# A change to a kernel

A Trainium2 kernel in raw Bass. Each change is traced through the code before it is run; then its result is given, and at the end why.

## The inputs

From the reference program:

~~~python
kernel_name = 'mk_xattn_seq_d2_seqx_r8_f318a0'
~~~

The reference program's inputs, by name, type and shape:

~~~text
x: float32 [64, 64, 128]
ctx_1024: float32 [64, 64, 128]
mask_BxS2_ik0: int32 [64, 64]
L0_xattn_w_qkv: float32 [128, 384]
L0_xattn_b_qkv: float32 [384]
L0_xattn_w_ckv: float32 [128, 256]
L0_xattn_b_ckv: float32 [256]
L0_xattn_g1: float32 [128]
L0_xattn_be1: float32 [128]
L0_xattn_g2: float32 [128]
L0_xattn_be2: float32 [128]
L0_xattn_gf: float32 [128]
L0_xattn_bf: float32 [128]
L0_xattn_w1: float32 [128, 512]
L0_xattn_b1: float32 [512]
L0_xattn_w2: float32 [512, 128]
L0_xattn_b2: float32 [128]
L1_xattn_ln_w: float32 [128]
L1_xattn_ln_b: float32 [128]
L1_xattn_wq: float32 [128, 128]
L1_xattn_bq: float32 [128]
L1_xattn_wk: float32 [128, 128]
L1_xattn_bk: float32 [128]
L1_xattn_wv: float32 [128, 128]
L1_xattn_bv: float32 [128]
L1_xattn_wo: float32 [128, 128]
L1_xattn_bo: float32 [128]
~~~

## The kernel

This version passes the check below. Parts that the changes do not touch are left out, as marked.

~~~python
from collections import namedtuple
from contextlib import ExitStack
import concourse.bass as bass
from concourse import mybir
ALU = mybir.AluOpType
ACT = mybir.ActivationFunctionType
AX_X = mybir.AxisListType.X
F32 = mybir.dt.float32
F16 = mybir.dt.float16
BF16 = mybir.dt.bfloat16
I32 = mybir.dt.int32
P = 128
B, T, D = 64, 64, 128
H, DH, F = 16, 8, 512
CB = 8
CHUNKS = B // CB
TOK = CB * T
TILES = TOK // P
FC = F // P
PARTS = 2
TERMS = 3
HALVES = 2
HR = P // HALVES
PAIRS = H // 2
A2 = PAIRS // HALVES
ROWS = TERMS * 2 * DH
VW = 16
TOPS = 32
# ... lines 29 to 31 left out
N_VEC = 12 + FC
KEYMASK = 32768.0
Q_HIGH, Q_LOW = slice(0, 2), slice(2, 3)
K_HIGH, K_LOW = slice(0, 3, 2), slice(1, 2)
SLOTS = 12
# ... lines 37 to 48 stand in the diff
        for _place, _rel in enumerate(_at):
            for _c in due(_rel, _s):
                UNIT[_s] = Unit(_layer, _c, _place, len(UNIT) + 1)
def units(s):
    return sum(a <= s for a in UNIT)
# ... lines 54 to 67 stand in the diff
        SIDES.append(("nat", _s))
    for _rel in BACK_AT:
        for _c in due(_rel, _s):
            SIDES.append(("back", _s))
def side_number(what, s):
    return SIDES.index((what, s)) + 1
C_ID = 0
CW = P
C_IDB, C_EQ, C_HK, C_OK, C_HQ = 0, P, 2 * P, 2 * P + T, 3 * P + T
CWB = C_HQ + P
C_S0 = 0
C_S1 = PAIRS * P
CWS = 2 * PAIRS * P
# ... lines 81 to 99 left out
def xattn_program(nc, io, consts, out):
    ctx = ExitStack()
    with ctx:
        def sb(name, shape, dt=F32):
            return ctx.enter_context(nc.sbuf_tensor(name, shape, dt))
        def many(n, name, shape, dt=F32):
            return [sb(f"{name}{m}", shape, dt) for m in range(n)]
        def sem(name):
            return ctx.enter_context(nc.semaphore(name))
        def sems(what, names):
            return {n: sem(f"{what}_{n}") for n in names}
        w_qkv = sb("w_qkv", [P, 3 * D])
        w_ckv = sb("w_ckv", [P, 2 * D])
# ... lines 113 to 115 left out
        vectors = sb("vectors", [N_VEC, P])
        cols = sb("cols", [P, N_VEC])
        (G1, BE1, GF, BF, LW, LB, BQ0, BK0, BKC, BQ1, BK1, BV1) = range(12)
# ... lines 119 to 121 left out
        row_b2 = sb("row_b2", [P, D])
        row_bv0 = sb("row_bv0", [P, D])
        row_bo = sb("row_bo", [P, D])
        half = sb("half", [P, TILES])
        cst = sb("cst", [P, CW + CWB])
        cstb = sb("cstb", [P, CWB], BF16)
        spread = sb("spread", [P, CWS], BF16)
        identity = cst[:, C_ID:C_ID + P]
        identity_b = cstb[:, C_IDB:C_IDB + P]
        eye_query = cstb[:, C_EQ:C_EQ + P]
        hide_key = cstb[:, C_HK:C_HK + T]
# ... lines 133 to 139 stand in the diff
        q_part = sb("q_part", [P, PARTS, TOK], F16)
        q1_part = sb("q1_part", [P, PARTS, TOK], F16)
        k_part = sb("k_part", [P, PARTS, CB, 2, T], F16)
        k1_part = sb("k1_part", [P, PARTS, TOK], F16)
        q_stack = many(2, "q_stack", [P, A2, 2, TOK], F16)
        k_stack = many(2, "k_stack", [P, A2, CB, 2 * T], F16)
        q1_stack = many(2, "q1_stack", [P, A2, 2, TOK], F16)
        k1_stack = many(2, "k1_stack", [P, A2, TOK], F16)
        v0 = many(2, "v0", [P, CB, H, VW])
        v1 = many(2, "v1", [P, TILES, H, 2, VW])
        probs = many(2, "probs", [P, H, T])
        top = many(3, "top", [P, TOPS // 2])
# ... lines 152 to 155 left out
        x1 = many(2, "x1", [P, TILES, D])
        normed_f = sb("normed_f", [P, TILES, D])
        normed_ft = sb("normed_ft", [P, TOK])
        hidden = sb("hidden", [P, FC, TOK])
        x2 = many(3, "x2", [P, TILES, D])
        normed_2 = sb("normed_2", [P, TILES, D])
# ... lines 162 to 168 left out
        NORMS = ("x", "x1", "x1_again", "x2")
        stat6 = {n: sb(f"stat6_{n}", [P, TILES, 6]) for n in NORMS}
        mean_var = {n: sb(f"mean_var_{n}", [P, TILES, 2]) for n in NORMS}
        var_eps = {n: sb(f"var_eps_{n}", [P, TILES]) for n in NORMS}
        rstd = {n: sb(f"rstd_{n}", [P, TILES]) for n in NORMS}
        w_nat = k1_full
        spread_in = hidden
        query = ctx.enter_context(nc.psum_tensor("query", [P, HALVES, 512], F32))
        key = ctx.enter_context(nc.psum_tensor("key", [P, HALVES, 512], F32))
        dense_bank = [ctx.enter_context(nc.psum_tensor(f"dense{n}", [P, 512], F32)) for n in (0, 1)]
        side = ctx.enter_context(nc.psum_tensor("side", [P, 512], F32))
        mixed = ctx.enter_context(nc.psum_tensor("mixed", [P, 512], F32))
        turned = mixed[:, 256:256 + P // 2].bitcast(BF16)
# ... lines 182 to 188 stand in the diff
        s_cols = sem("s_cols")
        s_cols_read = sem("s_cols_read")
        s_wt = sem("s_wt")
        s_wt_read = sem("s_wt_read")
        s_cast = sem("s_cast")
        s_clear_dve = sem("s_clear_dve")
        s_clear_pool = sem("s_clear_pool")
        s_half = sem("s_half")
        s_x = sem("s_x")
        s_ctx = sem("s_ctx")
        s_mask = sem("s_mask")
        s_out = sem("s_out")
        s_step = sem("s_step")
        s_done = sems("s_done", JOB_AT)
        s_read = sems("s_read", JOB_AT)
        s_high = sems("s_high", STACKS + ("k_ctx",))
        s_k1_low = sem("s_k1_low")
        s_store = sems("s_store", STACKS)
        s_fill = sems("s_fill", STACKS)
        s_var = sems("s_var", NORMS)
        s_rstd = sems("s_rstd", NORMS)
        s_norm = sems("s_norm", NORMS)
        s_scores_q = sem("s_scores_q")
        s_taken = sem("s_taken")
        s_top = sem("s_top")
        s_turned = sem("s_turned")
        s_row = sem("s_row")
        s_scores_k = sem("s_scores_k")
        s_probs = sem("s_probs")
        s_mixed = sem("s_mixed")
        s_o_t = sem("s_o_t")
        s_side = sem("s_side")
        s_side_read = sem("s_side_read")
        s_x1 = sem("s_x1")
        s_gain = sem("s_gain")
        s_offset = sem("s_offset")
        s_x1_b2 = sem("s_x1_b2")
        s_x2_bo = sem("s_x2_bo")
        s_x2 = sem("s_x2")
        s_keep = sem("s_keep")
        s_mask_row = sem("s_mask_row")
        tokens = lambda a: a.rearrange("(c t b) q d -> c (b q) t d", c=CHUNKS, b=2)
        x_d, ctx_d, out_d = tokens(io["x"]), tokens(io["ctx_1024"]), tokens(out)
# ... lines 232 to 235 left out
        col_of = [("L0_xattn_g1", 0), ("L0_xattn_be1", 0), ("L0_xattn_gf", 0), ("L0_xattn_bf", 0),
                  ("L1_xattn_ln_w", 0), ("L1_xattn_ln_b", 0), ("L0_xattn_b_qkv", 0),
                  ("L0_xattn_b_qkv", D), ("L0_xattn_b_ckv", 0), ("L1_xattn_bq", 0),
                  ("L1_xattn_bk", 0), ("L1_xattn_bv", 0)]
# ... lines 240 to 246 stand in the diff
                       for n, w in enumerate(("wq", "wk", "wv", "wo"))]
# ... lines 248 to 263 stand in the diff
                sp.wait_ge(s_high[name], c + 1)
                sp.dma_start(scratch[name][:, at], src).then_inc(s_store[name], 16)
            def store_low(name, c, at, src, made):
                sp.wait_ge(made, c + 1)
                sp.dma_start(scratch[name][:, at], src).then_inc(s_store[name], 16)
            def twice(a):
                return a.unsqueeze(1).broadcast_to([P, 2, TOK])
            def rows_of(name, h):
                return scratch[name].rearrange("(a h r) t x -> h (r t) a x", a=A2, h=HALVES)[h]
            def fill_keys(name, c, stack, first):
                sp.wait_ge(s_store[name], 32 * (c + 1))
                for h in range(HALVES):
                    at = HR * h + first
                    sp.dma_start(stack[at:at + ROWS], rows_of(name, h)).then_inc(s_fill[name], 16)
            def fill_queries(name, c, stack, first):
                sp.wait_ge(s_store[name], 32 * (c + 1))
                for h in range(HALVES):
                    for s in (0, 1):
                        n = ROWS // 2
# ... lines 283 to 295 stand in the diff
                    flat = k_part[:].rearrange("p h b s k -> p h (b s k)")
# ... lines 297 to 318 stand in the diff
                for c in due(39, s):
# ... lines 320 to 329 stand in the diff
                        sp.wait_ge(s_scores_k, last_unit(1, c - 2))
                    sp.wait_ge(s_mask_row, c + 1)
                    sp.dma_start(k1_stack[c % 2][0:P:HR], mask_row[0:2].unsqueeze(1).broadcast_to(
                        [2, A2, TOK])).then_inc(s_fill["k1"], 16)
                    store_high("k1", c, K_HIGH, twice(k1_part[:, 0]))
                    store_low("k1", c, K_LOW, k1_part[:, 1:2], s_k1_low)
                    fill_keys("k1", c, k1_stack[c % 2], 1)
                for c in due(20, s):
                    if c > 0:
                        sp.wait_ge(s_fill["q1"], 64 * c)
                    store_high("q1", c, Q_HIGH, twice(q1_part[:, 0]))
                    store_low("q1", c, Q_LOW, q1_part[:, 1:2], s_read["q1"])
                    if c == 0:
                        sp.wait_ge(s_clear_pool, N_POOL_CLEARS)
                    if c >= 2:
                        sp.wait_ge(s_scores_k, last_unit(1, c - 2))
                    fill_queries("q1", c, q1_stack[c % 2], 1)
                for c in due(9, s):
                    if c > 0:
                        sp.wait_ge(s_keep, c)
                        sp.wait_ge(s_mask_row, c)
                    sp.dma_start(mask_in[:], across(mask_d[c])).then_inc(s_mask, 16)
            sp.wait_ge(s_out, 16 * CHUNKS)
        @block.gpsimd
# ... lines 354 to 393 stand in the diff
                        pool.wait_ge(s_read["k1"], c)
                        pool.wait_ge(s_fill["k1"], 48 * c)
# ... lines 396 to 413 stand in the diff
                act.wait_ge(s_scores_k, u.number)
                nc.scalar.activation(probs[u.number % 2][:].rearrange("p h q -> p (h q)"),
                                     key[:].rearrange("p h x -> p (h x)"), ACT.Exp, scale=SCALE).then_inc(s_probs, 1)
            def copy_rows(u):
                act.wait_ge(s_turned, u.number)
                nc.scalar.copy(top_row[u.number % 2][:], turned).then_inc(s_row, 1)
            def copy_mixed(s, u):
# ... lines 421 to 424 left out
                if u.layer == 0:
                    dst = o_t[:, :, s % 2, :].rearrange("p (s a) q -> p a s q", s=2)
                    src = mixed[:, 0:256].rearrange("p (a s q) -> p a s q", a=2, s=2)
                else:
                    dst = o_t[:, :, s % 2, :]
                    src = mixed[:, 0:256].rearrange("p (g q) -> p g q", g=4)
                nc.scalar.copy(dst, src).then_inc(s_o_t, 1)
            def mix(c, n, s):
                act.wait_ge(s_side, side_number("back", s))
                if c > 0:
                    act.wait_ge(s_done["out"], c)
                at = 2 * P * n
                nc.scalar.activation(
                    mix_t[:, at:at + 2 * P].rearrange("p (t s q) -> p s t q", t=2, s=2),
                    side[:, 0:2 * P].rearrange("p (s t q) -> p s t q", s=2, t=2), ACT.Identity,
                    bias=cols[:, BV1:BV1 + 1]).then_inc(s_side_read, 1)
            def job(name, c):
                act.wait_ge(s_done[name], c + 1)
                return dense_bank[BANK[name, c]]
            def high(name, dst, src, bias):
                nc.scalar.activation(dst, src, ACT.Identity, bias=cols[:, bias:bias + 1]).then_inc(s_high[name], 1)
            def scaled(name, c, dst, gain, offset):
                nc.scalar.activation(dst[:], job(name, c)[:], ACT.Identity, scale=cols[:, gain:gain + 1],
                                     bias=cols[:, offset:offset + 1]).then_inc(s_read[name], 1)
            def by_batch(a):
                return a[:].rearrange("p (b k) -> p b k", k=T)
            def dense(s):
                for c in job_due("ctx_t", s, "b"):
# ... lines 453 to 458 stand in the diff
                    high("k_ctx", k_part[:, 0, :, 1, :], by_batch(job("k_ctx", c)), BKC)
                for c in job_due("x_t", s, "b"):
                    if c > 0:
                        act.wait_ge(s_done["v0b"], c)
                    scaled("x_t", c, normed_t, G1, BE1)
                for c in job_due("k0", s, "b"):
                    high("k", k_part[:, 0, :, 0, :], by_batch(job("k0", c)), BK0)
                for c in job_due("q0", s, "b"):
# ... lines 467 to 477 stand in the diff
                        nc.scalar.activation(hidden[:, f, :], job(f"w1_{f}", c)[:], ACT.Gelu,
                                             bias=cols[:, B1 + f:B1 + f + 1]).then_inc(s_read[f"w1_{f}"], 1)
                for c in job_due("k1", s, "b"):
                    act.wait_ge(s_read["k1"], c + 1)
                    if c > 0:
                        act.wait_ge(s_store["k1"], 32 * c)
                    nc.scalar.copy(k1_part[:, 0], k1_full[:]).then_inc(s_high["k1"], 1)
                for c in job_due("v1", s, "b"):
                    if c == 0:
                        act.wait_ge(s_clear_pool, N_POOL_CLEARS)
                    if c >= 2:
                        act.wait_ge(s_mixed, last_unit(1, c - 2))
                    src = job("v1", c)[:].rearrange("p (t h d) -> p t h d", t=TILES, d=DH)
                    for n in (0, 1):
# ... lines 492 to 515 stand in the diff
                    copy_mixed(s, UNIT[s])
# ... lines 517 to 523 stand in the diff
        def _(pe):
            started = []
            def open_job(name, c):
                assert ORDER[len(started)] == (name, c)
                started.append((name, c))
                if len(started) > 2:
                    old, old_c = ORDER[len(started) - 3]
                    pe.wait_ge(s_read[old], old_c + 1)
                return dense_bank[BANK[name, c]]
            def transposes(name, c, src):
                b = open_job(name, c)
                for n in range(TILES):
                    ins = nc.tensor.transpose(b[:, n * P:(n + 1) * P], src[:, n, :], identity)
                ins.then_inc(s_done[name], 1)
            def product(name, c, w, src):
                b = open_job(name, c)
                nc.tensor.matmul(b[:], w, src[:], start=True, stop=True).then_inc(s_done[name], 1)
            def by_tokens(name, c, src_t, w):
# ... lines 542 to 545 left out
                ins.then_inc(s_done[name], 1)
            def values_of_0(name, c, first):
                b = open_job(name, c)
                for n in range(4):
                    at = slice((first + n) * T, (first + n + 1) * T)
# ... lines 551 to 554 left out
                ins.then_inc(s_done[name], 1)
            def down(name, c, tiles):
                b = open_job(name, c)
                for n in tiles:
                    for f in range(FC):
                        ins = nc.tensor.matmul(b[:, n * D:(n + 1) * D], hidden[:, f, n * P:(n + 1) * P], w2[:, f, :],
                                               start=(f == 0), stop=(f == FC - 1))
                ins.then_inc(s_done[name], 1)
# ... lines 563 to 569 stand in the diff
                    pe.wait_ge(s_read["ctx_t"], c + 1)
                    product("k_ctx", c, w_ckv[:, 0:D], ctx_t[c % 3])
                for c in job_due("x_t", s, where):
                    pe.wait_ge(s_norm["x"], c + 1)
                    transposes("x_t", c, normed)
                for c in job_due("k0", s, where):
                    if c == 0:
                        pe.wait_ge(s_w_qkv, 16)
                    pe.wait_ge(s_read["x_t"], c + 1)
# ... lines 579 to 585 left out
                for c in job_due("f_t", s, where):
                    pe.wait_ge(s_norm["x1_again"], c + 1)
                    transposes("f_t", c, normed_f)
                for f in range(FC):
                    for c in job_due(f"w1_{f}", s, where):
                        pe.wait_ge(s_read["f_t"], c + 1)
                        product(f"w1_{f}", c, w1[:, f * P:(f + 1) * P], normed_ft)
                for c in job_due("w2a", s, where):
                    pe.wait_ge(s_read["w1_3"], c + 1)
# ... lines 595 to 601 left out
                for c in job_due("x2_t", s, where):
                    pe.wait_ge(s_norm["x2"], c + 1)
                    transposes("x2_t", c, normed_2)
                for c in job_due("q1", s, where):
                    pe.wait_ge(s_read["x2_t"], c + 1)
                    product("q1", c, w_t[:, 0, :], normed_2t)
                for c in job_due("out", s, where):
                    pe.wait_ge(s_side_read, side_number("back", SLOTS * c + BACK_AT[1]))
                    by_tokens("out", c, mix_t, w_t[:, 3, :])
            def by_query(u):
# ... lines 612 to 621 left out
                if u.layer == 0:
                    for h in range(HALVES):
                        rows = slice(HR * h, HR * h + HR)
# ... lines 625 to 628 left out
                    for a in range(A2):
                        for n in (0, 1):
                            for h in range(HALVES):
                                rows = slice(HR * h, HR * h + ROWS)
# ... lines 633 to 636 left out
                else:
                    for a in range(A2):
                        for n in (0, 1):
                            at = slice((2 * b + n) * T, (2 * b + n + 1) * T)
                            for m in (0, 1):
                                for h in range(HALVES):
                                    rows = slice(HR * h, HR * h + ROWS + 1)
# ... lines 644 to 649 left out
            def by_key(u):
# ... lines 651 to 653 left out
                if u.layer == 0:
                    for h in range(HALVES):
                        rows = slice(HR * h, HR * h + HR)
# ... lines 657 to 659 left out
                    for a in range(A2):
                        for h in range(HALVES):
                            rows = slice(HR * h, HR * h + ROWS)
# ... lines 663 to 666 left out
                for a in range(A2):
                    for h in range(HALVES):
                        rows = slice(HR * h, HR * h + ROWS)
                        at = (C_S1 if u.layer else C_S0) + P * (A2 * h + a)
# ... lines 671 to 673 left out
                if u.layer == 1:
                    for a in range(A2):
                        for n in (0, 1):
                            at = slice((2 * b + n) * T, (2 * b + n + 1) * T)
                            for h in range(HALVES):
                                rows = slice(HR * h, HR * h + ROWS + 1)
# ... lines 680 to 684 left out
            def values(s, u):
                c, b = u.chunk, u.place
                if b == 0:
                    pe.wait_ge(s_read["v1" if u.layer else "v0b"], c + 1)
# ... lines 689 to 693 left out
                if u.layer == 0:
                    for p in range(PAIRS):
                        j, a = p % 4, p // 4
                        at = 2 * (A2 * (p % HALVES) + p // HALVES)
# ... lines 698 to 701 left out
                else:
                    for h in range(H):
                        j, g = h % 4, h // 4
                        at = 2 * (A2 * (h // 2 % HALVES) + h // 2 // HALVES) + h % 2
# ... lines 706 to 717 left out
            def side_free(what, s):
                if side_number(what, s) > 1:
                    pe.wait_ge(s_side_read, side_number(what, s) - 1)
            def to_tokens(s):
                pe.wait_ge(s_o_t, units(s - 1))
                side_free("nat", s)
                for n in range(4):
                    ins = nc.tensor.transpose(side[:, n * P:(n + 1) * P], o_t[:, n].rearrange("p b q -> p (b q)"),
                                              identity)
                ins.then_inc(s_side, 1)
            def to_features(s):
                side_free("back", s)
# ... lines 730 to 740 stand in the diff
                    by_query(UNIT[s + 3])
                if ("nat", s) in SIDES:
                    to_tokens(s)
# ... lines 744 to 747 left out
                    by_key(UNIT[s + 1])
                if s in UNIT:
                    values(s, UNIT[s])
# ... lines 751 to 757 stand in the diff
                    ins.then_inc(s_wt, 1)
                    pe.wait_ge(s_wt_read, 1)
            assert started == ORDER
        @block.vector
        def _(dve):
# ... lines 763 to 767 left out
            def job(name, c):
                dve.wait_ge(s_done[name], c + 1)
                return dense_bank[BANK[name, c]]
            def flat(a):
                return a[:].rearrange("p t d -> p (t d)")
            def stats(name, src, tiles):
                for t in tiles:
                    ins = nc.vector.bn_stats(stat6[name][:, t, :], src[:, t, :])
                step(ins)
                for t in tiles:
                    ins = nc.vector.bn_aggr(mean_var[name][:, t, :], stat6[name][:, t, :])
                step(ins)
# ... lines 780 to 785 stand in the diff
                                               op1=ALU.subtract).then_inc(s_read[name], 1)
            def by_batch(a):
                return a[:].rearrange("p (b k) -> p b k", k=T)
            def take_top(u):
# ... lines 790 to 796 left out
                nc.vector.tensor_tensor(halves[:, :, 0], maxima, halves[:, :, 1], ALU.subtract).then_inc(s_top, 1)
            def normalize(s, u):
                c = u.chunk
                dve.wait_ge(s_side, side_number("nat", s))
                if u.layer == 0:
# ... lines 802 to 806 left out
                    for n in (0, 1):
                        num = nat[:, n].rearrange("p (a w) -> p a w", w=32)[:, :, VW * n:VW * n + DH]
                        ins = nc.vector.tensor_tensor(
                            o_nat[:, 0, :].rearrange("p (a s d) -> p a s d", s=2, d=DH)[:, :, n, :], num,
                            rden[:, 8 * n:8 * n + 8].unsqueeze(2).broadcast_to([P, PAIRS, DH]), ALU.mult)
                    ins.then_inc(s_side_read, 1)
                    dve.wait_ge(s_side_read, side_number("nat", s))
# ... lines 814 to 821 stand in the diff
                    both = rden[:].rearrange("p (h s) -> p h s", s=2)
                    step(nc.vector.reciprocal(both, nat[:, :, :, DH]))
                    for n in (0, 1):
                        ins = nc.vector.tensor_tensor(
                            o_nat[:, n, :].rearrange("p (h d) -> p h d", d=DH), nat[:, :, n, 0:DH],
                            both[:, :, n].unsqueeze(2).broadcast_to([P, H, DH]), ALU.mult)
                    ins.then_inc(s_side_read, 1)
            def add_x1(name, c, first):
                ins = nc.vector.tensor_tensor(flat(x2[c % 3])[:, first:first + TOK // 2],
                                              job(name, c)[:, first:first + TOK // 2],
# ... lines 832 to 843 stand in the diff
                    low("k0", "k", c, k_part[:, 1, :, 0, :], by_batch(job("k0", c)), BK0, k_part[:, 0, :, 0, :])
                for c in job_due("q0", s, "b"):
                    low("q0", "q", c, q_part[:, 1], job("q0", c)[:], BQ0, q_part[:, 0])
                for name, first in (("v0a", 0), ("v0b", 4)):
                    for c in job_due(name, s, "b"):
                        if c == 0:
                            dve.wait_ge(s_late, N_LATE)
                        if c >= 2:
                            dve.wait_ge(s_mixed, last_unit(0, c - 2))
                        nc.vector.tensor_tensor(
                            v0[c % 2][:, first:first + 4, :, 0:DH],
# ... lines 855 to 875 stand in the diff
                        dve.wait_ge(s_high["k1"], c)
                        dve.wait_ge(s_k1_low, c)
                    nc.vector.scalar_tensor_tensor(
                        out=k1_full[:], in0=job("k1", c)[:], scalar=cols[:, BK1:BK1 + 1], in1=keep[:], op0=ALU.add,
                        op1=ALU.mult).then_inc(s_read["k1"], 1)
                for c in job_due("q1", s, "b"):
                    low("q1", "q1", c, q1_part[:, 1], job("q1", c)[:], BQ1, q1_part[:, 0])
                for c in job_due("out", s, "b"):
                    dve.wait_ge(s_x2_bo, c + 1)
                    if c > 0:
# ... lines 886 to 902 stand in the diff
_INS = ["x", "ctx_1024", "mask_BxS2_ik0", "L0_xattn_w_qkv", "L0_xattn_b_qkv", "L0_xattn_w_ckv", "L0_xattn_b_ckv",
        "L0_xattn_g1", "L0_xattn_be1", "L0_xattn_g2", "L0_xattn_be2", "L0_xattn_gf", "L0_xattn_bf", "L0_xattn_w1",
        "L0_xattn_b1", "L0_xattn_w2", "L0_xattn_b2", "L1_xattn_ln_w", "L1_xattn_ln_b", "L1_xattn_wq", "L1_xattn_bq",
        "L1_xattn_wk", "L1_xattn_bk", "L1_xattn_wv", "L1_xattn_bv", "L1_xattn_wo", "L1_xattn_bo"]
def kernel(**inputs):
# ... lines 908 to 912 left out
    arrays, io = {}, {}
    for name in _INS + ["constants"]:
        a = _np.ascontiguousarray(constants() if name == "constants" else inputs[name])
        arrays[f"in_{name}"] = a
        io[name] = nc.dram_tensor(f"in_{name}", a.shape, _mybir.dt.from_np(a.dtype), kind="ExternalInput").ap()
# ... lines 918 to 921 left out
~~~

## The check

Each version is built for the chip and then run in the instruction-level simulator with its race detector on. The run must end, and the outputs must be finite and agree with the reference within bounds. A version can fail by a data race, a semaphore race, a deadlock, NaN or inf, wrong values, a read of memory that it has not written, or a refusal by the build. The simulator fills memory that was never written with NaN and refuses most reads of bytes that still belong to an earlier tile.

## Change 1, to the kernel above

~~~diff
--- before.py
+++ after.py
@@ -37,12 +37,15 @@
 L0_AT = (0, 1, 2, 3, 6, 7, 8, 9)
 L1_AT = (28, 29, 34, 35)
 BACK_AT = (31, 37)
-FIRST, END = -23, SLOTS * (CHUNKS - 1) + 42
+EARLY = 6
+FIRST, END = -24, SLOTS * (CHUNKS - 1) + 42
 ALL = range(FIRST, END)
 Unit = namedtuple("Unit", "layer chunk place number")
 def due(rel, s):
     c, left = divmod(s - rel, SLOTS)
     return [c] if left == 0 and 0 <= c < CHUNKS else []
+def due_in(rel, s):
+    return [c for c in due(rel, s) if c > 1] + [c for c in due(rel, s + EARLY) if c < 2]
 UNIT = {}
 for _s in ALL:
     for _layer, _at in ((0, L0_AT), (1, L1_AT)):
@@ -54,14 +57,15 @@
 def last_unit(layer, c):
     return max(u.number for u in UNIT.values() if (u.layer, u.chunk) == (layer, c))
 JOBS = (("ctx_t", -16, "b"), ("k_ctx", -15, "b"), ("x_t", -14, "b"), ("k0", -13, "b"), ("q0", -12, "b"),
-        ("v0a", -11, "b"), ("v0b", -7, "b"), ("f_t", 13, "b"), ("w1_0", 14, "a"), ("w1_1", 14, "a"),
-        ("w1_2", 14, "b"), ("w1_3", 14, "b"), ("w2a", 15, "b"), ("w2b", 16, "b"), ("k1", 18, "b"), ("v1", 18, "b"),
-        ("x2_t", 18, "b"), ("q1", 19, "b"), ("out", 39, "b"))
+        ("v0a", -11, "b"), ("v0b", -6, "b"), ("f_t", 14, "a"), ("w1_0", 14, "b"), ("w1_1", 14, "b"),
+        ("w1_2", 15, "b"), ("w1_3", 15, "b"), ("w2a", 16, "a"), ("k1", 16, "b"), ("w2b", 17, "a"), ("v1", 18, "b"),
+        ("x2_t", 19, "a"), ("q1", 19, "b"), ("out", 39, "b"))
 JOB_AT = {name: (rel, where) for name, rel, where in JOBS}
-ORDER = [(name, c) for s in ALL for where in "ab" for name, rel, w in JOBS if w == where for c in due(rel, s)]
+def job_due(name, s, where):
+    rel, at = JOB_AT[name]
+    return [] if at != where else due(rel, s) if rel > 0 else due_in(rel, s)
+ORDER = [(name, c) for s in ALL for where in "ab" for name, _, _ in JOBS for c in job_due(name, s, where)]
 BANK = {job: n % 2 for n, job in enumerate(ORDER)}
-def job_due(name, s, where):
-    return due(JOB_AT[name][0], s) if JOB_AT[name][1] == where else []
 SIDES = []
 for _s in ALL:
     if _s % 2 == 0 and _s - 1 in UNIT:
@@ -133,7 +137,7 @@
         own_keys = cstb[:, C_OK:C_OK + P]
         hide_query = cstb[:, C_HQ:C_HQ + P]
         x_in = many(3, "x_in", [P, TILES, D])
-        ctx_in = sb("ctx_in", [P, TILES, D])
+        ctx_in = many(2, "ctx_in", [P, TILES, D])
         normed = sb("normed", [P, TILES, D])
         normed_t = sb("normed_t", [P, TOK])
         ctx_t = many(3, "ctx_t", [P, TOK])
@@ -182,7 +186,8 @@
         STACKS = ("k", "q", "k1", "q1")
         scratch = {n: nc.dram_tensor(f"scratch_{n}", (P, TERMS, 2 * TOK if n == "k" else TOK), F16).ap()
                    for n in STACKS}
-        s_const = sem("s_const")
+        s_identity = sem("s_identity")
+        s_vectors = sem("s_vectors")
         s_w_ckv = sem("s_w_ckv")
         s_w_qkv = sem("s_w_qkv")
         s_late = sem("s_late")
@@ -240,7 +245,8 @@
         vector_loads = [(vectors[n:n + 1, :], io[v][o:o + D].rearrange("(a p) -> a p", a=1))
                         for n, (v, o) in enumerate(col_of)]
         vector_loads += [(vectors[B1:B1 + FC, :], io["L0_xattn_b1"].rearrange("(c p) -> c p", p=P))]
-        late_loads = [(spread_in[:].rearrange("p a b -> p (a b)"), consts[:, CW + CWB:CW + CWB + CWS]),
+        late_loads = [(cst[:, CW:CW + CWB], consts[:, CW:CW + CWB]),
+                      (spread_in[:].rearrange("p a b -> p (a b)"), consts[:, CW + CWB:CW + CWB + CWS]),
                       (row_bv0[0:T], io["L0_xattn_b_qkv"][2 * D:3 * D].partition_broadcast(T)),
                       (row_bv0[T:P], io["L0_xattn_b_ckv"][D:2 * D].partition_broadcast(T))]
         late_loads += [(w_nat[:, n * D:(n + 1) * D], io[f"L1_xattn_{w}"])
@@ -248,16 +254,17 @@
         late_loads += [(w1[:], io["L0_xattn_w1"]), (w2[:], io["L0_xattn_w2"].rearrange("(c p) n -> p c n", p=P)),
                        (row_g2[:], across(io["L0_xattn_g2"])), (row_be2[:], across(io["L0_xattn_be2"])),
                        (row_b2[:], across(io["L0_xattn_b2"])), (row_bo[:], across(io["L1_xattn_bo"]))]
-        N_CONST, N_LATE = 16 * (1 + len(vector_loads)), 16 * len(late_loads)
-        dve_clears = [(q_stack[0][:], 0.0), (mixed[:, 256:256 + P // 2], 0.0), (top[0][:], 0.0), (top[1][:], 0.0),
-                      (top[2][:], 0.0), (v0[0][:], 0.0), (v0[0][:, :, :, DH:DH + 1], 1.0), (q_stack[1][:], 0.0),
-                      (v0[1][:], 0.0), (v0[1][:, :, :, DH:DH + 1], 1.0)]
+        N_VECTORS, N_LATE = 16 * len(vector_loads), 16 * len(late_loads)
+        first_clears = [(q_stack[0][:].bitcast(F32), 0.0), (mixed[:, 256:256 + P // 2], 0.0), (top[0][:], 0.0),
+                        (top[1][:], 0.0), (top[2][:], 0.0), (v0[0][:], 0.0), (v0[0][:, :, :, DH:DH + 1], 1.0)]
+        second_clears = [(q_stack[1][:].bitcast(F32), 0.0), (v0[1][:], 0.0), (v0[1][:, :, :, DH:DH + 1], 1.0)]
         pool_clears = []
         for n in (0, 1):
-            pool_clears += [(q1_stack[n][:], 0.0), (q1_stack[n][0:1], KEYMASK), (q1_stack[n][HR:HR + 1], KEYMASK),
-                            (v1[n][:], 0.0), (v1[n][0:T, :, :, 0, DH:DH + 1], 1.0),
-                            (v1[n][T:P, :, :, 1, DH:DH + 1], 1.0)]
-        N_DVE_CLEARS, N_POOL_CLEARS = len(dve_clears), len(pool_clears)
+            pool_clears += [(q1_stack[n][:].bitcast(F32), 0.0), (q1_stack[n][0:1], KEYMASK),
+                            (q1_stack[n][HR:HR + 1], KEYMASK), (v1[n][:], 0.0),
+                            (v1[n][0:T, :, :, 0, DH:DH + 1], 1.0), (v1[n][T:P, :, :, 1, DH:DH + 1], 1.0)]
+        N_FIRST_CLEARS, N_POOL_CLEARS = len(first_clears), len(pool_clears)
+        N_DVE_CLEARS = N_FIRST_CLEARS + len(second_clears)
         @block.sync
         def _(sp):
             def store_high(name, c, at, src):
@@ -283,13 +290,13 @@
                         at = HR * h + first + n * s
                         sp.dma_start(stack[at:at + n, :, s], rows_of(name, h)[n * s:n * s + n]).then_inc(
                             s_fill[name], 16)
-            sp.dma_start(x_in[0][:], x_d[0]).then_inc(s_x, 16)
-            sp.dma_start(ctx_in[:], ctx_d[0]).then_inc(s_ctx, 16)
+            for c in (0, 1):
+                sp.dma_start(x_in[c][:], x_d[c]).then_inc(s_x, 16)
+                sp.dma_start(ctx_in[c][:], ctx_d[c]).then_inc(s_ctx, 16)
             for dst, src in vector_loads[0::2]:
-                sp.dma_start(dst, src).then_inc(s_const, 16)
-            sp.dma_start(w_qkv[:], io["L0_xattn_w_qkv"]).then_inc(s_w_qkv, 16)
+                sp.dma_start(dst, src).then_inc(s_vectors, 16)
             for s in ALL:
-                for c in due(-13, s):
+                for c in due_in(-12, s):
                     if c > 0:
                         sp.wait_ge(s_fill["k"], 32 * c)
                     sp.wait_ge(s_high["k_ctx"], c + 1)
@@ -297,22 +304,19 @@
                     store_high("k", c, K_HIGH, flat[:, 0].unsqueeze(1).broadcast_to([P, 2, 2 * TOK]))
                     sp.wait_ge(s_read["k_ctx"], c + 1)
                     store_low("k", c, K_LOW, flat[:, 1:2], s_read["k0"])
-                for c in due(-12, s):
+                for c in due_in(-11, s):
+                    if c > 0:
+                        sp.wait_ge(s_fill["q"], 64 * c)
+                    store_high("q", c, Q_HIGH, twice(q_part[:, 0]))
+                    store_low("q", c, Q_LOW, q_part[:, 1:2], s_read["q0"])
+                    if c < 2:
+                        sp.wait_ge(s_clear_dve, N_DVE_CLEARS if c else N_FIRST_CLEARS)
                     if c >= 2:
                         sp.wait_ge(s_scores_k, last_unit(0, c - 2))
                     fill_keys("k", c, k_stack[c % 2][:].rearrange("p a b x -> p a (b x)"), 0)
-                for c in due(-11, s):
-                    if c > 0:
-                        sp.wait_ge(s_fill["q"], 64 * c)
-                    store_high("q", c, Q_HIGH, twice(q_part[:, 0]))
-                    store_low("q", c, Q_LOW, q_part[:, 1:2], s_read["q0"])
-                    if c == 0:
-                        sp.wait_ge(s_clear_dve, N_DVE_CLEARS)
-                    if c >= 2:
-                        sp.wait_ge(s_scores_k, last_unit(0, c - 2))
                     fill_queries("q", c, q_stack[c % 2], 0)
                 for c in due(-22, s):
-                    if c > 0:
+                    if c >= 2:
                         if c >= 3:
                             sp.wait_ge(s_x1, TILES * (c - 2))
                         sp.dma_start(x_in[c % 3][:], x_d[c]).then_inc(s_x, 16)
@@ -320,10 +324,10 @@
                     sp.wait_ge(s_read["out"], c + 1)
                     sp.dma_start(out_d[c], result[:]).then_inc(s_out, 16)
                 for c in due(-20, s):
-                    if c > 0:
-                        sp.wait_ge(s_done["ctx_t"], c)
-                        sp.dma_start(ctx_in[:], ctx_d[c]).then_inc(s_ctx, 16)
-                for c in due(19, s):
+                    if c >= 2:
+                        sp.wait_ge(s_done["ctx_t"], c - 1)
+                        sp.dma_start(ctx_in[c % 2][:], ctx_d[c]).then_inc(s_ctx, 16)
+                for c in due(17, s):
                     if c > 0:
                         sp.wait_ge(s_fill["k1"], 48 * c)
                     if c >= 2:
@@ -354,40 +358,35 @@
         def _(pool):
             def rows(v):
                 return v[:].unsqueeze(1).broadcast_to([P, TILES, D])
-            def norm_rows(c, name, src, dst):
+            def root(c, name):
                 pool.wait_ge(s_var[name], c + 1)
                 nc.gpsimd.tensor_tensor(rstd[name][:], var_eps[name][:], half[:], ALU.pow).then_inc(s_rstd[name], 1)
-                pool.wait_ge(s_rstd[name], c + 1)
-                for t in range(TILES):
-                    ins = nc.gpsimd.tensor_scalar(dst[:, t, :], src[:, t, :], mean_var[name][:, t, 0:1],
-                                                  rstd[name][:, t:t + 1], ALU.subtract, ALU.mult)
-                ins.then_inc(s_norm[name], 1)
             nc.gpsimd.memset(half[:], -0.5).then_inc(s_half, 1)
             pool.wait_ge(s_half, 1)
-            nc.gpsimd.dma_start(w_ckv[:], io["L0_xattn_w_ckv"]).then_inc(s_w_ckv, 16)
-            for dst, src in late_loads:
+            for dst, src in late_loads[0:6]:
+                nc.gpsimd.dma_start(dst, src).then_inc(s_late, 16)
+            root(0, "x")
+            for dst, src in late_loads[6:]:
                 nc.gpsimd.dma_start(dst, src).then_inc(s_late, 16)
             for s in ALL:
-                if s == -13:
+                if s == -5:
                     for n, (dst, value) in enumerate(pool_clears):
                         nc.gpsimd.memset(dst, value).then_inc(s_clear_pool, 1)
                         pool.wait_ge(s_clear_pool, n + 1)
                     pool.wait_ge(s_late, N_LATE)
-                for c in due(-16, s):
-                    if c > 0:
-                        pool.wait_ge(s_done["x_t"], c)
-                    norm_rows(c, "x", x_in[c % 3], normed)
+                for c in due_in(-17, s):
+                    if c > 0:
+                        root(c, "x")
                 for c in due(10, s):
-                    if c > 0:
-                        pool.wait_ge(s_done["f_t"], c)
-                    norm_rows(c, "x1", x1[c % 2], normed_f)
+                    root(c, "x1")
+                for c in due(11, s):
                     pool.wait_ge(s_norm["x1"], c + 1)
                     nc.gpsimd.tensor_tensor(normed_f[:], normed_f[:], rows(row_g2), ALU.mult).then_inc(s_gain, 1)
                     pool.wait_ge(s_gain, c + 1)
                     nc.gpsimd.tensor_tensor(normed_f[:], normed_f[:], rows(row_be2), ALU.add).then_inc(s_offset, 1)
+                    nc.gpsimd.tensor_tensor(x1[c % 2][:], x1[c % 2][:], rows(row_b2), ALU.add).then_inc(s_x1_b2, 1)
                 for c in due(12, s):
-                    norm_rows(c, "x1_again", normed_f, normed_f)
-                    nc.gpsimd.tensor_tensor(x1[c % 2][:], x1[c % 2][:], rows(row_b2), ALU.add).then_inc(s_x1_b2, 1)
+                    root(c, "x1_again")
                 for c in due(13, s):
                     pool.wait_ge(s_mask, 16 * (c + 1))
                     if c > 0:
@@ -396,18 +395,16 @@
                     nc.gpsimd.tensor_scalar(keep[:], mask_in[:], 0, 0, ALU.is_equal, ALU.is_equal).then_inc(s_keep, 1)
                     nc.gpsimd.tensor_scalar(mask_row[:], mask_in[:], 0, -KEYMASK, ALU.is_equal,
                                             ALU.mult).then_inc(s_mask_row, 1)
-                for c in due(17, s):
-                    if c > 0:
-                        pool.wait_ge(s_done["x2_t"], c)
-                    norm_rows(c, "x2", x2[c % 3], normed_2)
-                    pool.wait_ge(s_norm["x2"], c + 1)
-                    nc.gpsimd.tensor_tensor(x2[c % 3][:], x2[c % 3][:], rows(row_bo), ALU.add).then_inc(s_x2_bo, 1)
-                for c in due(18, s):
+                for c in due(16, s):
                     pool.wait_ge(s_high["k1"], c + 1)
                     if c > 0:
                         pool.wait_ge(s_store["k1"], 32 * c)
                     nc.gpsimd.tensor_tensor(k1_part[:, 1], k1_full[:], k1_part[:, 0], ALU.subtract).then_inc(
                         s_k1_low, 1)
+                for c in due(17, s):
+                    root(c, "x2")
+                    pool.wait_ge(s_norm["x2"], c + 1)
+                    nc.gpsimd.tensor_tensor(x2[c % 3][:], x2[c % 3][:], rows(row_bo), ALU.add).then_inc(s_x2_bo, 1)
         @block.scalar
         def _(act):
             def exp(u):
@@ -453,6 +450,10 @@
                     if c >= 3:
                         act.wait_ge(s_done["v1"], c - 2)
                     nc.scalar.copy(ctx_t[c % 3][:], job("ctx_t", c)[:]).then_inc(s_read["ctx_t"], 1)
+                    if c == 0:
+                        act.wait_ge(s_cols, 1)
+                        nc.scalar.copy(cols[:], query[:, 1, 0:N_VEC]).then_inc(s_cols_read, 1)
+                        act.wait_ge(s_cols_read, 1)
                 for c in job_due("k_ctx", s, "b"):
                     if c > 0:
                         act.wait_ge(s_store["k"], 32 * c)
@@ -467,11 +468,7 @@
                     if c > 0:
                         act.wait_ge(s_store["q"], 32 * c)
                     high("q", q_part[:, 0], job("q0", c)[:], BQ0)
-                for c in job_due("f_t", s, "b"):
-                    if c > 0:
-                        act.wait_ge(s_done["w1_3"], c)
-                    scaled("f_t", c, normed_ft, GF, BF)
-                for c in job_due("w1_3", s, "b"):
+                for c in job_due("w1_1", s, "b"):
                     if c > 0:
                         act.wait_ge(s_done["w2b"], c)
                     for f in range(FC):
@@ -492,24 +489,29 @@
                         r = slice(T * n, T * n + T)
                         ins = nc.scalar.copy(v1[c % 2][r, :, :, n, 0:DH], src[r])
                     ins.then_inc(s_read["v1"], 1)
-                for c in job_due("x2_t", s, "b"):
+                for c in job_due("q1", s, "b"):
+                    if c > 0:
+                        act.wait_ge(s_store["q1"], 32 * c)
+                    high("q1", q1_part[:, 0], job("q1", c)[:], BQ1)
+            def dense_first(s):
+                for c in job_due("f_t", s, "a"):
+                    if c > 0:
+                        act.wait_ge(s_done["w1_3"], c)
+                    scaled("f_t", c, normed_ft, GF, BF)
+                for c in job_due("x2_t", s, "a"):
                     if c > 0:
                         act.wait_ge(s_done["q1"], c)
                     scaled("x2_t", c, normed_2t, LW, LB)
-                for c in job_due("q1", s, "b"):
-                    if c > 0:
-                        act.wait_ge(s_store["q1"], 32 * c)
-                    high("q1", q1_part[:, 0], job("q1", c)[:], BQ1)
-            nc.scalar.dma_start(cst[:], consts[:, 0:CW + CWB]).then_inc(s_const, 16)
+            nc.scalar.dma_start(identity, consts[:, 0:CW]).then_inc(s_identity, 16)
+            nc.scalar.dma_start(w_ckv[:], io["L0_xattn_w_ckv"]).then_inc(s_w_ckv, 16)
             for dst, src in vector_loads[1::2]:
-                nc.scalar.dma_start(dst, src).then_inc(s_const, 16)
-            act.wait_ge(s_cols, 1)
-            nc.scalar.copy(cols[:], query[:, 1, 0:N_VEC]).then_inc(s_cols_read, 1)
-            act.wait_ge(s_cols_read, 1)
+                nc.scalar.dma_start(dst, src).then_inc(s_vectors, 16)
+            nc.scalar.dma_start(w_qkv[:], io["L0_xattn_w_qkv"]).then_inc(s_w_qkv, 16)
             for s in ALL:
                 for n, rel in enumerate(BACK_AT):
                     for c in due(rel, s):
                         mix(c, n, s)
+                dense_first(s)
                 if s + 1 in UNIT:
                     exp(UNIT[s + 1])
                 if s in UNIT:
@@ -517,7 +519,7 @@
                 if s + 2 in UNIT:
                     copy_rows(UNIT[s + 2])
                 dense(s)
-                if s == -10:
+                if s == -5:
                     act.wait_ge(s_wt, 1)
                     nc.scalar.copy(w_t[:].rearrange("p w n -> p (w n)"), side[:]).then_inc(s_wt_read, 1)
         @block.tensor
@@ -563,7 +565,9 @@
             def dense(s, where):
                 for c in job_due("ctx_t", s, where):
                     pe.wait_ge(s_ctx, 16 * (c + 1))
-                    transposes("ctx_t", c, ctx_in)
+                    transposes("ctx_t", c, ctx_in[c % 2])
+                    if c == 0:
+                        columns()
                 for c in job_due("k_ctx", s, where):
                     if c == 0:
                         pe.wait_ge(s_w_ckv, 16)
@@ -730,11 +734,13 @@
                 for n in (0, 1):
                     ins = nc.tensor.transpose(side[:, n * P:(n + 1) * P], o_nat[:, n, :], identity)
                 ins.then_inc(s_side, 1)
-            pe.wait_ge(s_const, N_CONST)
-            nc.tensor.transpose(query[:, 1, 0:N_VEC], vectors[:], cst[0:N_VEC, C_ID:C_ID + N_VEC]).then_inc(s_cols, 1)
-            pe.wait_ge(s_cols_read, 1)
+            def columns():
+                pe.wait_ge(s_vectors, N_VECTORS)
+                nc.tensor.transpose(query[:, 1, 0:N_VEC], vectors[:], cst[0:N_VEC, C_ID:C_ID + N_VEC]).then_inc(s_cols, 1)
+            pe.wait_ge(s_identity, 16)
             for s in ALL:
                 if s == -3:
+                    pe.wait_ge(s_cols_read, 1)
                     pe.wait_ge(s_cast, 2)
                     pe.wait_ge(s_clear_dve, N_DVE_CLEARS)
                 if s + 3 in UNIT:
@@ -751,7 +757,7 @@
                 if s + 2 in UNIT:
                     top_to_rows(UNIT[s + 2])
                 dense(s, "b")
-                if s == -10:
+                if s == -5:
                     pe.wait_ge(s_late, N_LATE)
                     for n in range(4):
                         ins = nc.tensor.transpose(side[:, n * D:(n + 1) * D], w_nat[:, n * D:(n + 1) * D], identity)
@@ -780,6 +786,12 @@
                 if TILES - 1 in tiles:
                     nc.vector.tensor_scalar(var_eps[name][:], mean_var[name][:, :, 1], EPS, None, ALU.add).then_inc(
                         s_var[name], 1)
+            def norm_rows(c, name, src, dst):
+                dve.wait_ge(s_rstd[name], c + 1)
+                for t in range(TILES):
+                    ins = nc.vector.tensor_scalar(dst[:, t, :], src[:, t, :], mean_var[name][:, t, 0:1],
+                                                  rstd[name][:, t:t + 1], ALU.subtract, ALU.mult)
+                ins.then_inc(s_norm[name], 1)
             def low(name, part, c, dst, src, bias, high):
                 dve.wait_ge(s_high[part], c + 1)
                 nc.vector.scalar_tensor_tensor(out=dst, in0=src, scalar=cols[:, bias:bias + 1], in1=high, op0=ALU.add,
@@ -814,8 +826,6 @@
                     nc.vector.tensor_tensor(x1[c % 2][:, tile, :], x_in[c % 3][:, tile, :], o_nat[:, 0, :],
                                             ALU.add).then_inc(s_x1, 1)
                     dve.wait_ge(s_x1, TILES * c + tile + 1)
-                    if c > 0:
-                        dve.wait_ge(s_norm["x1"], c)
                     stats("x1", x1[c % 2], (tile,))
                 else:
                     nat = side[:].rearrange("p (h s w) -> p h s w", h=H, s=2)
@@ -832,12 +842,16 @@
                                               flat(x1[c % 2])[:, first:first + TOK // 2], ALU.add)
                 ins.then_inc(s_read[name], 1)
             def dense(s):
-                for c in due(-17, s):
+                for c in due_in(-17, s):
                     dve.wait_ge(s_x, 16 * (c + 1))
-                    if c > 0:
-                        dve.wait_ge(s_norm["x"], c)
                     stats("x", x_in[c % 3], range(TILES))
+                for c in due_in(-16, s):
+                    if c > 0:
+                        dve.wait_ge(s_done["x_t"], c)
+                    norm_rows(c, "x", x_in[c % 3], normed)
                 for c in job_due("k_ctx", s, "b"):
+                    if c == 0:
+                        dve.wait_ge(s_cols_read, 1)
                     low("k_ctx", "k_ctx", c, k_part[:, 1, :, 1, :], by_batch(job("k_ctx", c)), BKC,
                         k_part[:, 0, :, 1, :])
                 for c in job_due("k0", s, "b"):
@@ -855,21 +869,27 @@
                             job(name, c)[:].rearrange("p (b h d) -> p b h d", b=4, d=DH),
                             row_bv0[:].rearrange("p (h d) -> p h d", d=DH).unsqueeze(1).broadcast_to([P, 4, H, DH]),
                             ALU.add).then_inc(s_read[name], 1)
+                for c in due(11, s):
+                    if c > 0:
+                        dve.wait_ge(s_done["f_t"], c)
+                    norm_rows(c, "x1", x1[c % 2], normed_f)
                 for c in due(12, s):
                     dve.wait_ge(s_offset, c + 1)
-                    if c > 0:
-                        dve.wait_ge(s_norm["x1_again"], c)
                     stats("x1_again", normed_f, range(TILES))
-                for c in job_due("w2a", s, "b"):
+                for c in due(13, s):
+                    norm_rows(c, "x1_again", normed_f, normed_f)
+                for c in job_due("w2a", s, "a"):
                     dve.wait_ge(s_x1_b2, c + 1)
                     add_x1("w2a", c, 0)
-                for c in job_due("w2b", s, "b"):
+                for c in job_due("w2b", s, "a"):
                     add_x1("w2b", c, TOK // 2)
                 for c in due(17, s):
                     dve.wait_ge(s_read["w2b"], c + 1)
-                    if c > 0:
-                        dve.wait_ge(s_norm["x2"], c)
                     stats("x2", x2[c % 3], range(TILES))
+                for c in due(18, s):
+                    if c > 0:
+                        dve.wait_ge(s_done["x2_t"], c)
+                    norm_rows(c, "x2", x2[c % 3], normed_2)
                 for c in job_due("k1", s, "b"):
                     dve.wait_ge(s_keep, c + 1)
                     if c > 0:
@@ -886,17 +906,22 @@
                         dve.wait_ge(s_out, 16 * c)
                     nc.vector.tensor_tensor(flat(result), job("out", c)[:], flat(x2[c % 3]), ALU.add).then_inc(
                         s_read["out"], 1)
-            for n, (dst, value) in enumerate(dve_clears):
-                nc.vector.memset(dst, value).then_inc(s_clear_dve, 1)
-                dve.wait_ge(s_clear_dve, n + 1)
+            def clear(what, done):
+                for n, (dst, value) in enumerate(what):
+                    nc.vector.memset(dst, value).then_inc(s_clear_dve, 1)
+                    dve.wait_ge(s_clear_dve, done + n + 1)
+            clear(first_clears[0:5], 0)
             for s in ALL:
                 if s + 3 in UNIT:
                     take_top(UNIT[s + 3])
                 if s % 2 == 0 and s - 1 in UNIT:
                     normalize(s, UNIT[s - 1])
                 dense(s)
-                if s == -10:
-                    dve.wait_ge(s_const, N_CONST)
+                if s == -23:
+                    clear(first_clears[5:], 5)
+                if s == -12:
+                    clear(second_clears, N_FIRST_CLEARS)
+                if s == -5:
                     dve.wait_ge(s_late, N_LATE)
                     nc.vector.tensor_copy(cstb[:], cst[:, CW:CW + CWB]).then_inc(s_cast, 1)
                     nc.vector.tensor_copy(spread[:], spread_in[:].rearrange("p a b -> p (a b)")).then_inc(s_cast, 1)
~~~

### Trace

1. Inventory, in diff order.
- Schedule: `EARLY = 6`, `FIRST = -24`, and `due_in` moves chunks 0 and 1 six slots earlier. `JOBS`, `ORDER` and `BANK` are rebuilt.
- Memory: `ctx_in` becomes two buffers. `s_const` splits into `s_identity` and `s_vectors`. The rest of `cst` becomes a late load. The clears split into 7 + 3, with F32 bitcasts.
- SP: x and ctx of chunks 0 and 1 are issued together on `s_x` and `s_ctx`. `fill_keys` moves behind the q stores, and k1 moves to slot 17.
- Pool: `norm_rows` leaves and `root` stays; the low part of k1 moves to 16.
- ACT: `cols` copy inside `dense`, new `dense_first`, hidden loop keyed to `w1_1`, new load order.
- PE: `columns()` after the ctx_t transposes, and `s_cols_read` awaited at -3.
- DVE: `norm_rows`, split clears, casts at -5.

2. Slots by hand.
- ctx_t runs at -22, -10, 8; x_t at -20, -8, 10; k0 at -19, -7, 11; q0 at -18, -6, 12; v0a at -17, -5, 13; v0b at -12, 0, 18.
- Units of chunks 0, 1, 2 begin at 0, 12, 24, so the values are ready.
- Is the PE job order equal to `ORDER`? Slots modulo 12 shared in one `where` are 3b (w1_2, w1_3, out), 6b (v0b, v1) and 2b (w1_0, w1_1). The printed PE code keeps those orders, with v0b and v1 partly in omitted lines. The assert holds as far as it can be read.

3. Bank reuse. For w1_2, `open_job` waits for the read of w1_0; for w1_3, the read of w1_1. ACT supplies both in slot 14. Two banks alternate over `ORDER`, so each waits for the job two places back.

4. ACT hidden loop. `for c in job_due("w1_1", s, "b")` runs all four f in slot 14, but w1_2 and w1_3 are issued by PE in slot 15b. Can PE reach 15b while ACT waits?
- Take s = 26 for ACT (chunk 1) and s = 27 for PE. `values` of unit 27 needs exp(27), issued by ACT at 26 before `dense`. by_key of unit 28 needs `copy_rows` of 28, also at 26 before `dense`.
- `top_to_rows` of unit 29 writes the `mixed` bank, which copy_mixed(27) reads in ACT slot 27, after the blocked loop. If `top_to_rows` waits for that copy, a cycle exists. If `copy_mixed` waits for `s_turned` instead, none does. The deciding lines are left out, so this stays open and cannot carry the verdict.

5. Removed Pool norm and its waits.
- DVE `norm_rows` waits `s_rstd[name] >= c+1`; `root` waits `s_var`.
- May `var_eps` be overwritten under Pool? DVE's next `stats` follows its own wait on `s_rstd`, so the read is over.
- May `rstd` be overwritten under DVE? The next `root` needs `s_var`, incremented by a later DVE instruction than the rows, with `step` waits between. VectorE is strict FIFO, so this is ordered.
- `normed`, `normed_f` and `normed_2` keep the waits on `s_done` of x_t, f_t and x2_t. `mean_var` now has DVE readers only.
- Pool's `x1 += b2` comes after `s_norm["x1"]`, so the DVE read of `x1` is finished; `add_x1` waits `s_x1_b2`.

6. Columns and constants. PE transposes `vectors` after `s_vectors >= N_VECTORS`, a total count over both queues. ACT copies into `cols` and waits. DVE waits `s_cols_read` before its first bias use at k_ctx, and PE waits it before by_query at -3. `cst[:, CW:]` is read only at -5 after `N_LATE`. `hidden` and `k1_full` are first rewritten near slots 14 and 16, after the casts and the `w_nat` transposes.

7. Clears. DVE does five before the loop, two at -23 and three at -12. SP's fill of chunk 0 at -17 waits 7; chunk 1 at -5 waits 10. v0a writes `v0[0]` at -17 and `v0[1]` at -5, both after their clears. The bitcast F32 patterns cover even counts of F16 with value 0, a legal memset. Could Pool and DVE deadlock at the start? `root(0, "x")` needs stats at -23, which needs only `s_x`, so that question closes.

8. ctx reuse. For c = 2, SP waits `s_done["ctx_t"] >= 1`, so chunk 0 is out of `ctx_in[0]`. For c = 7 it waits 6, so chunk 5 is out of `ctx_in[1]`. x for c = 2 goes to `x_in[2]`, unused so far. The growth is 4 * 128 * 4 = 2048 bytes per partition; the total cannot be formed.

9. The opening loads.
- New code: `for c in (0, 1): sp.dma_start(x_in[c][:], x_d[c]).then_inc(s_x, 16)`, and the same for `s_ctx`. No wait separates c = 0 from c = 1.
- DVE at -23 runs `dve.wait_ge(s_x, 16 * (c + 1))`, value 16 for c = 0. PE at -22 runs `pe.wait_ge(s_ctx, 16 * (c + 1))`, also 16.
- Can the second load's increments meet the first wait? The Trainium skill's DMA page says up to 16 engines each post their own +1, completion is not FIFO per issuing engine, and two DMAs in flight on one semaphore let the earlier threshold pass before the earlier data has landed. With both in flight `s_x` can reach 32, so 16 may be, say, 12 from chunk 0 and 4 from chunk 1. Then `bn_stats` reads unlanded parts of `x_in[0]`.
- Does the same queue close it? By that page, no.
- Before the change, chunk 1's x was issued at -10, after SP's waits on `s_read["k0"]` had proved chunk 0 consumed; ctx waited on `s_done["ctx_t"]`. Both orderings are gone for chunk 1.

10. Do other counted loads share this? `s_vectors` and `s_late` are awaited at their totals, fills at 32, 48 or 64 per chunk, and stores at 32 per chunk. `s_mask` is reissued only after `s_keep`. Only `s_x` and `s_ctx` have a partial wait with two loads in flight.

11. Weighing. The shared semaphore is met first, at DVE slot -23 and PE slot -22, and no printed line closes it. Its kind is a wait that different increments can satisfy, with a data race on `x_in[0]` or `ctx_in[0]` as the consequence. The w1 loop of step 4 is a later possible deadlock resting on unseen lines. The remaining handoffs close. The forecast is a semaphore race on `s_x`; the main doubt is whether the check treats two loads of one queue as ordered.

Verdict before the run: it fails with a semaphore race (chance of passing: 40 in 100).

### Result

The version failed with a semaphore race.

~~~text
SemaphoreRace: DVE (I-9021) waits for semaphore $113 s_x >= 16, which can be met by SP (I-52) (incremented it to 16) and also by SP (I-54) (incremented it to 32): on hardware the wait may pass after either.
~~~

## Trying a fix

Step 9 found it: SP's I-52 and I-54 are the `x_in` loads of chunks 0 and 1, and DVE's I-9021 waits for 16 of their shared 32. `s_ctx` has the same slip. Both first waits must count the whole opening pair; later loads remain ordered behind chunk consumption.

~~~diff
--- before.py
+++ after.py
@@ -565,5 +565,5 @@
             def dense(s, where):
                 for c in job_due("ctx_t", s, where):
-                    pe.wait_ge(s_ctx, 16 * (c + 1))
+                    pe.wait_ge(s_ctx, 16 * max(c + 1, 2))
                     transposes("ctx_t", c, ctx_in[c % 2])
                     if c == 0:
@@ -844,5 +844,5 @@
             def dense(s):
                 for c in due_in(-17, s):
-                    dve.wait_ge(s_x, 16 * (c + 1))
+                    dve.wait_ge(s_x, 16 * max(c + 1, 2))
                     stats("x", x_in[c % 3], range(TILES))
                 for c in due_in(-16, s):
~~~

Chunks 0 and 1 now both wait for 32, the sum of their two loads. Chunk 2 is loaded only after SP's waits on `s_high["k_ctx"]` and `s_read["k0"]` at 2, which prove both inputs of chunk 1 consumed, so its increments cannot race. The opening loads wait for nothing, so no deadlock arises from them, and no space is added. The open risk is a hidden fault, mainly the `w1_1` loop against the left-out mixed-bank waits. Chance of passing: 77 in 100.

The patched version passed the check.

The pass confirms that the two patched waits together leave no fault the check finds; neither was tested alone, nor was the version run on a chip. The patch cures the race but over-orders: chunk 0's first use now also waits for chunk 1's load. One forecast detail is too strong: x of chunk 1 is landed, not consumed, since `normalize` still reads `x_in[c % 3]`.

## Why change 1 failed

The deciding rule comes from the Trainium skill's DMA page: while two loads are in flight on one semaphore, the count of the first, here 16, does not show that the first has landed, and one queue does not change that. In the first kernel, chunk 1's loads were issued only after SP had seen work that depended on chunk 0's. A chip could be harmed: that page reports stale partitions observed on trn2 from such sharing. This kernel was not run on one.

The trace in hindsight. The forecast of a semaphore race was right, and step 9 decided it. The message confirms the `s_x` half. The `s_ctx` half rests on the code and the DMA page, because the patched version changed both waits at once. One detail of step 9 is too strong: before the change, SP's waits on `s_read["k0"]` proved that chunk 0's x had landed, not that it was consumed, since `normalize` reads `x_in[0]` later. The ordering that step 9 draws from it needs only the landing.

Recounting the slots of step 2, the 7 + 3 clears of step 7, the 2048 bytes and the reuse counts 1 and 6 of step 8 against the code gives the same numbers.

Step 4 stayed open on left-out lines about `top_to_rows` and `copy_mixed`. The patched version keeps that `w1_1` loop and ended its simulator run, so no deadlock arises there in the check. The comparison with `ORDER` in step 2 also relied partly on left-out lines; the same job order built and passed.

To carry over. When a change prefetches several chunks by DMA onto one counted semaphore, list every load that can be in flight at each wait. Where several of them can be in flight together, a threshold below the total that includes all of them does not prove that the first has landed, even when all were issued from one queue. A load issued only after the earlier ones are known to have landed does not disturb their waits.
